# A change to a kernel

A Trainium2 kernel in raw Bass. Each change is traced through the code before it is run; then its result is given, and at the end why.

## The inputs

From the reference program:

~~~python
kernel_name = 'mk_seq_postln_d1_jaxref_r4_2717a1'
~~~

The reference program's inputs, by name, type and shape:

~~~text
L0_attn_x: float32 [16, 1024, 256]
L0_attn_Wq: float32 [256, 256]
L0_attn_bq: float32 [256]
L0_attn_Wk: float32 [256, 256]
L0_attn_bk: float32 [256]
L0_attn_Wv: float32 [256, 256]
L0_attn_bv: float32 [256]
L0_attn_Wo: float32 [256, 256]
L0_attn_bo: float32 [256]
L0_ffn_W1: float32 [1024, 256]
L0_ffn_b1: float32 [1024]
L0_ffn_W2: float32 [256, 1024]
L0_ffn_b2: float32 [256]
~~~

## The kernel

This version passes the check below. Parts that the changes do not touch are left out, as marked.

~~~python
import numpy as np
import concourse.bass as bass
from concourse import mybir
from contextlib import ExitStack
B, S, D = 16, 1024, 256
H, HD = 16, 16
F = 1024
P = 128
G = 4
HG = H // G
TQ = S // G
TL = TQ // P
TT = S // P
KC = D // P
FT = F // P
# ... lines 16 to 18 left out
VW = HD + 1
PARTS = 2
TERMS = 3
ROWS = TERMS * HD
# ... lines 23 to 29 stand in the diff
EPS = 1e-5
# ... lines 31 to 45 stand in the diff
    batch, quarter = (b + 1, g + 2) if g < 2 else (b + 2, g - 2)
# ... lines 47 to 60 stand in the diff
def maximum_tiles(b, g, n, last):
    before = 4 * (STEPS - MAX_AHEAD)
    if b == g == 0 and n < before:
        return 0, 1, FIRST_TILES[n]
# ... lines 65 to 67 left out
    at = (n + 4 * MAX_AHEAD) % (4 * STEPS)
    return b + (g + ahead) // G, (g + ahead) % G, [(at, at)]
def in_first_unit():
    before = 4 * (STEPS - MAX_AHEAD)
    parts, at = [], 0
# ... lines 73 to 78 left out
        parts.append(tiles)
    return parts
FIRST_TILES = in_first_unit()
# ... lines 82 to 88 stand in the diff
    for quarter in range(G + 1):
        for step in END_STEPS.split(", "):
            kind, name = step.strip().split(" ", 1)
            at = quarter if kind == "new" else quarter - 1
            if 0 <= at < G:
                yield kind, at, name
def wait_used(engine, semaphore, count):
    if count > 0:
        engine.wait_ge(semaphore, count)
def build(nc, x, xt, wqk, bqk, wv, bvc, wo, bo, w1, b1, w2, b2, rope, ident, out):
# ... lines 99 to 103 left out
    AX = mybir.AxisListType
    qk_d = nc.dram_tensor("qk_parts", (B, 2, D, PARTS, S), fp32).ap()
# ... lines 106 to 108 left out
    m_d = nc.dram_tensor("maxima", (B, G, MROWS, HG * S), fp32).ap()
    with ExitStack() as ctx:
        def sb(name, shape, dt=fp32):
            return ctx.enter_context(nc.sbuf_tensor(name, shape, dt))
        def pb(name, shape):
            return ctx.enter_context(nc.psum_tensor(name, shape, fp32))
        def sem(name):
            return ctx.enter_context(nc.semaphore(name))
        id_sb = sb("id_sb", [P, P])
# ... lines 118 to 121 left out
        wo_sb = sb("wo_sb", [P, KC, D])
# ... lines 123 to 140 left out
        v_st = sb("v_st", [P, G, TL, HG, VW])
        qa = [sb(f"qa{i}", [P, HALF, S], fp32r) for i in range(RING)]
        ka = [sb(f"ka{i}", [P, HALF, S], fp32r) for i in range(RING)]
        v_sb = [sb(f"v_sb{i}", [P, TT, HG, VW]) for i in range(2)]
# ... lines 145 to 152 stand in the diff
        rden = sb("rden", [P, H * TQ // P])
        att_t = sb("att_t", [P, KC, TQ])
        xn = sb("xn", [P, TL, D])
        xb = sb("xb", [P, TL, D])
# ... lines 157 to 167 left out
        st2 = sb("st2", [P, TL, 6])
        mv2 = sb("mv2", [P, TL, 2])
        ve2 = sb("ve2", [P, TL])
        rstd2 = sb("rstd2", [P, TL])
# ... lines 172 to 184 stand in the diff
            xn_loaded xb_done h1b_done y2_done stats2_done moments2_done var2_done rstd2_done centred res_done out_stored""".split()
        s = {n: sem(n) for n in names}
        qk_loaded = [sem(f"qk_loaded{i}") for i in range(RING)]
        v_loaded = [sem(f"v_loaded{i}") for i in range(2)]
        at_stored = [sem(f"at_stored{i}") for i in range(QH)]
        def upto(b, g, each, n):
            return b * (G * each) + (g * each + n)
# ... lines 192 to 196 left out
            return ((b * G + g) // RING + 1) * 16 * QK_DMAS
        def operand(ring, b, g, j, rows):
            base = j // HALF * UPPER
# ... lines 200 to 206 stand in the diff
        def half_of(tokens, half):
            return tokens[:, :].rearrange("p (k h i) -> p k h i", h=2, i=UPPER)[:, :, half, :]
        def table_of(g):
            return (cs_sb[:, i, g * TQ:(g + 1) * TQ].unsqueeze(1).broadcast_to([P, 2, TQ]) for i in range(2))
        def rotate_even(wait, engine, b, g):
            cos, sin = table_of(g)
            wait_used(wait, s["roped"], upto(b, g, 2, 0))
            wait_used(wait, s["parts_done"], upto(b, g, 1, 0))
            wait.wait_ge(s["even_taken"], upto(b, g, 1, 1))
            engine.tensor_tensor(rot[:, :, 0, :], ev_sb[:, :, :], cos, ALU.mult).then_inc(s["products"], 1)
            engine.tensor_tensor(rot[:, :, 1, :], ev_sb[:, :, :], sin, ALU.mult).then_inc(s["products"], 1)
        def rotate_odd(wait, engine, b, g):
            tt = engine.tensor_tensor
            cos, sin = table_of(g)
            wait.wait_ge(s["odd_taken"], upto(b, g, 1, 1))
            tt(os_[:, :, :], od_sb[:, :, :], sin, ALU.mult).then_inc(s["products"], 1)
            tt(oc[:, :, :], od_sb[:, :, :], cos, ALU.mult).then_inc(s["products"], 1)
            wait.wait_ge(s["products"], upto(b, g, 4, 4))
# ... lines 225 to 227 left out
            tt(rot[:, :, 0, :], rot[:, :, 0, :], os_[:, :, :], ALU.subtract).then_inc(s["roped"], 1)
            tt(rot[:, :, 1, :], rot[:, :, 1, :], oc[:, :, :], ALU.add).then_inc(s["roped"], 1)
        def split(wait, engine, b, g):
            tt = engine.tensor_tensor
            wait.wait_ge(s["roped"], upto(b, g, 2, 2))
            tt(parts[:, :, :, 1, :], rot[:, :, :, :], parts[:, :, :, 0, :], ALU.subtract).then_inc(s["parts_done"], 1)
        @block.sync
        def _(sp):
            def proj_in(b, g):
                wait_used(sp, s["xt_low"], upto(b, g, 1, 0))
                sp.dma_start(xt_sb[:, :, :], xt[b].rearrange("(c p) t -> p c t", p=P)[:, :, g * TQ:(g + 1) * TQ]
                             ).then_inc(s["xt_loaded"], 16)
            def proj_out(b, g):
                sp.wait_ge(s["v_taken"], upto(b, g, 1, 1))
                sp.dma_start(v_d[b].rearrange("g p n -> p g n")[:, :, g * TL * HG * VW:(g + 1) * TL * HG * VW],
                             v_st[:, :, :, :, :].rearrange("p g t h c -> p g (t h c)")).then_inc(s["v_stored"], 16)
                sp.wait_ge(s["parts_done"], upto(b, g, 1, 1))
                for i in range(2):
                    sp.dma_start(
                        qk_d[b, i].rearrange("(p e) a t -> p (e a) t", e=2)[:, :, g * TQ:(g + 1) * TQ],
                        parts[:, i].rearrange("p e a t -> p (e a) t").bitcast(fp32)).then_inc(s["parts_stored"], 16)
            def load_qk(b, g):
# ... lines 250 to 252 left out
                wait_used(sp, s["s2_ready"], upto(b, g, HG * STEPS, (1 - RING) * HG * STEPS))
                for i, ring, order in ((1, ka, K_PARTS), (0, qa, Q_PARTS)):
                    rows = qk_d[b, i, g * HG * HD:(g + 1) * HG * HD].rearrange("(u h r) a t -> u a r h t", u=2, r=HD)
                    for half in range(2):
                        for n, a in enumerate(order):
                            base = half * UPPER + n * HD
                            sp.dma_start(ring[slot_of(b, g)][base:base + HD, :, :].bitcast(fp32), rows[half, a]
                                         ).then_inc(qk_loaded[slot_of(b, g)], 16)
            def load_v(b, g):
# ... lines 262 to 270 stand in the diff
                                 m_d[b, g][:, half * HALF * S:(half + 1) * HALF * S]).then_inc(s["m_loaded"], 16)
            def store_attention(b, g, qh):
                sp.wait_ge(s["o_taken"], upto(b, g, QH, qh + 1))
# ... lines 274 to 278 left out
            def attention_in(b, g):
                heads = at_d[b].rearrange("g (j c) s -> (g j) c s", c=P // HG)[:, :, g * TQ:(g + 1) * TQ]
                sp.wait_ge(at_stored[g // QH], upto(b, G, 16, 0))
                sp.dma_start(den[:, :], heads[:, HD, :].rearrange("h (t c) -> h t c", c=H * TQ // P)).then_inc(s["den_loaded"], 16)
                wait_used(sp, s["att_done"], upto(b, g, 1, 0))
                for c in range(KC):
                    sp.dma_start(ao[:, c, :], heads[c * H // KC:(c + 1) * H // KC, 0:HD, :]).then_inc(s["o_loaded"], 16)
                sp.wait_ge(s["recip_done"], upto(b, g, 1, 1))
                sp.dma_start(rd_d[b, g].rearrange("h (t c) -> (h t) c", c=H * TQ // P), rden[:, :]).then_inc(s["rd_stored"], 16)
# ... lines 288 to 295 left out
            def unit(b, g, tail, last, first, tail_before):
                proj = projected(b, g)
# ... lines 298 to 303 left out
                if not (last and g == G - 1):
                    load_v(b + (g + 1) // G, (g + 1) % G)
                if tail if g else tail_before:
# ... lines 307 to 323 stand in the diff
            proj_in(0, 0)
            sp.dma_start(wqk_raw.rearrange("p (c i e m) -> p c i e m", c=KC, i=2, e=2), wqk).then_inc(s["weights_loaded"], 16)
            sp.dma_start(bqk_sb[:, :, :], bqk).then_inc(s["weights_loaded"], 16)
            sp.dma_start(wv_raw.rearrange("p (c f) -> p c f", c=KC), wv.rearrange("(c p) f -> p c f", p=P)).then_inc(s["weights_loaded"], 16)
# ... lines 328 to 332 left out
            sp.dma_start(id_sb[:, :], ident).then_inc(s["consts_loaded"], 16)
            sp.dma_start(wo_sb[:, :, :], wo.rearrange("(c p) f -> p c f", p=P)).then_inc(s["consts_loaded"], 16)
# ... lines 335 to 341 left out
            sp.wait_ge(s["rows_set"], 2 * RING)
# ... lines 343 to 363 left out
        def _(pe):
            halves = [0]
            def in_halves(banks, terms, phase, first=True, last=True, turn=0):
                if phase == 1:
                    pe.wait_ge(s["halves_done"], halves[0])
                for n, pair in enumerate(terms):
                    for half in range(2):
                        out_ = half ^ phase ^ turn
                        stationary, moving = pair[out_]
                        rows = slice(half * UPPER, (half + 1) * UPPER)
                        done = nc.tensor.matmul(banks[out_], stationary[rows], moving[rows],
                                                start=(first and phase == 0 and n == 0),
                                                stop=(last and phase == 1 and n == len(terms) - 1))
                if phase == 0:
# ... lines 378 to 385 stand in the diff
                        wait_used(pe, s[what], n)
                terms = []
                for c in range(KC):
                    for wp, xp in ((0, 0), (1, 0), (0, 1)):
                        if kind == "v":
# ... lines 391 to 406 stand in the diff
                    elif name == "f0":
                        pe.wait_ge(s["t4_taken"], upto(b, g, 2, 2))
# ... lines 409 to 415 stand in the diff
                    for n in range(KC * TL):
                        for half in range(2):
                            rows = slice(half * UPPER, (half + 1) * UPPER)
                            last = nc.tensor.transpose(banks[half][:, n * UPPER:(n + 1) * UPPER],
                                                       h1[rows, n % TL, n // TL * P:(n // TL + 1) * P], id_sb[rows, rows])
# ... lines 421 to 429 stand in the diff
                             for c in range(KC) for part in range(2)]
                    last = in_halves(banks, terms, phase)
                    ready, free = "f_ready", [("f_taken", upto(b, g, FT // 2, n + 1))]
                else:
                    terms = [[(hid_r[part][:, f, tl * P:(tl + 1) * P], w2_sb[:, f, :]) for tl in range(TL)]
# ... lines 435 to 441 stand in the diff
            def whole(job_, *args):
                for phase in range(2):
                    free = job_(*args[:3], phase, *args[3:])
                return free
            def maximum(b, g, tiles):
                for at, n in tiles:
# ... lines 448 to 468 stand in the diff
                if n == 0:
                    pe.wait_ge(s["m_loaded"], upto(b, g, 32, 32))
                wait_used(pe, s["exp_done"], upto(b, g, HG * STEPS, n + 1 - SC_BANKS))
                nc.tensor.matmul(sc[upto(b, g, HG * STEPS, n) % SC_BANKS][:, :], operand(ka, b, g, j, ROWS + MROWS)[:, tt * P:(tt + 1) * P],
# ... lines 473 to 475 left out
            def weigh(b, g, st_):
# ... lines 477 to 481 left out
                pe.wait_ge(s["exp_done"], upto(b, g, HG * STEPS, HG * (st_ + 1)))
                if tt == 0:
                    wait_used(pe, s["o_taken"], upto(b, g, QH, qh))
                for j in range(HG):
                    last = nc.tensor.matmul(ob[32 * j:32 * j + VW, :], v_sb[g % 2][:, tt, j, :], prob[st_ % 2][:, j, :],
                                            start=(tt == 0), stop=(tt == TT - 1))
                last.then_inc(s["pv_done"], 1)
            def weigh_before(b, g, st_, first):
                if st_ > 0:
                    weigh(b, g, st_ - 1)
                elif not (first and g == 0):
# ... lines 493 to 505 stand in the diff
                            free = run(job_, 0, free)
                        scores(b, g, st_, 1, tiles[1])
                        if not job_:
                            weigh_before(b, g, st_, first)
                        scores(b, g, st_, 2, tiles[2])
                        if job_:
                            free = run(job_, 1, free)
# ... lines 513 to 515 left out
            pe.wait_ge(s["ones_set"], 1)
            pe.wait_ge(s["weights_low"], 2)
            free = []
            for g in range(G):
                for name in ("e", "o", "v"):
                    free = whole(proj_job, 0, g, name, free)
            pe.wait_ge(s["v_taken"], G)
            pe.wait_ge(s["abs_summed"], 2)
# ... lines 524 to 532 stand in the diff
            pe.wait_ge(s["consts_loaded"], 96)
            pe.wait_ge(s["bias_spread"], KC)
            pe.wait_ge(s["thr_half"], 1)
# ... lines 536 to 543 stand in the diff
            batch(1)
            for b in range(2, B - 2):
                batch(b)
# ... lines 547 to 549 left out
            pe.wait_ge(s["exp_done"], B * G * HG * STEPS)
            pe.wait_ge(s["s1_taken"], B * G * NS1)
            pe.wait_ge(s["o_taken"], B * G * QH)
            frees = {job[0].name: [("t6_taken", upto(B - 1, 0, TL, 0))]}
            for kind, g, name in end_steps():
                if name[0] in "tfg" and name[1].isdigit():
                    bank = banks_of(name, True)[0].name
                    frees[bank] = whole(tail_job, B - 1, g, name, frees.get(bank, []), True)
        @block.scalar
        def _(act):
            def exps(b, g, st_, j):
                n = 4 * st_ + j
                act.wait_ge(s["s2_ready"], upto(b, g, HG * STEPS, n + 1))
# ... lines 563 to 566 left out
            def take_outputs(b, g, qh):
                act.wait_ge(s["pv_done"], upto(b, g, STEPS, (qh + 1) * TT))
                wait_used(act, at_stored[qh], upto(b, g, 16, 0))
                nc.scalar.activation(at_st[qh][:, :], ob[:, :], ACT.Copy).then_inc(s["o_taken"], 1)
            def split_x(b, g):
                act.wait_ge(s["xt_loaded"], upto(b, g, 16, 16))
# ... lines 573 to 578 stand in the diff
                    for tl in range(TL):
                        done = nc.scalar.activation(
                            v_st[:, :, tl, :, 0:HD],
# ... lines 582 to 588 stand in the diff
                for i in range(2):
                    done = nc.scalar.activation((ev_sb, od_sb)[eo][:, i, :], job[i][:, 0:TQ], ACT.Identity,
                                                bias=bqk_sb[:, i, eo:eo + 1], scale=(Q_SCALE, 1.0)[i])
                done.then_inc(s[full + "_taken"], 1)
            def tail_job(b, g, name, end=False):
                banks = banks_of(name, end)
# ... lines 595 to 599 left out
                if name[0] == "f":
                    n = int(name[1])
                    act.wait_ge(s["f_ready"], upto(b, g, FT // 2, n + 1))
                    wait_used(act, s["hid_low"], upto(b, g, FT // 2, n - 1))
# ... lines 604 to 608 left out
            def batch(b, tail=True, first=False):
                for g in range(G):
                    for st_ in range(STEPS):
                        exps(b, g, st_, 0)
                        if st_ == TT + 1:
                            take_outputs(b, g, 0)
                        if st_ == 1 and not (first and g == 0):
# ... lines 616 to 622 stand in the diff
                        exps(b, g, st_, 3)
                        if st_ == SECOND_SPLIT_STEP:
                            for at in projected(b, g)[1:]:
# ... lines 626 to 630 left out
            for w, raw in ((wqk_r, wqk_raw), (wv_r, wv_raw)):
                high = w[0][:, :, :, :, :].rearrange("p c i e m -> p (c i e m)") if w is wqk_r else (
                    w[0][:, :, :].rearrange("p c f -> p (c f)"))
                nc.scalar.activation(high, raw, ACT.Copy).then_inc(s["weights_high"], 1)
            nc.scalar.activation(bqk_sb[:, 0, :], bqk_sb[:, 0, :], ACT.Copy, scale=Q_SCALE).then_inc(s["bias_scaled"], 1)
            split_x(0, 0)
            act.wait_ge(s["ones_set"], 1)
# ... lines 638 to 659 left out
        def _(dve):
            def maximum(b, g, tiles):
                for at, n in tiles:
                    j, qt, kh = tile_of(n)
# ... lines 664 to 687 stand in the diff
                    dve.wait_ge(s["stats" + tag], upto(b, g, TL, tl))
                nc.vector.bn_stats(stats[:, tl, :], src[:, tl, :]).then_inc(s["stats" + tag], 1)
            def moments_of(b, g, stats, moments, var, tag):
                nc.vector.bn_aggr(moments[:, 0, :], stats[:, 0, :]).then_inc(s["moments" + tag], 1)
                dve.wait_ge(s["moments" + tag], upto(b, g, TL, 1))
                dve.wait_ge(s["stats" + tag], upto(b, g, TL, 2))
                nc.vector.tensor_scalar(var[:, 0:1], moments[:, 0, 1:2], EPS, None, ALU.add).then_inc(s["var" + tag], 1)
                nc.vector.bn_aggr(moments[:, 1, :], stats[:, 1, :]).then_inc(s["moments" + tag], 1)
                dve.wait_ge(s["moments" + tag], upto(b, g, TL, 2))
                nc.vector.tensor_scalar(var[:, 1:2], moments[:, 1, 1:2], EPS, None, ALU.add).then_inc(s["var" + tag], 1)
            def take_low_parts(b, g):
                for half in range(2):
                    dve.wait_ge(s["t4_high"], upto(b, g, 2, half + 1))
                    nc.vector.tensor_tensor(half_of(h1_t[1], half), job[half][:, 0:TQ].rearrange("p (k i) -> p k i", i=UPPER),
                                            half_of(h1_t[0], half), ALU.subtract).then_inc(s["t4_taken"], 1)
# ... lines 703 to 711 left out
            def first_norm(b, g, step):
                if step is None:
                    return
                kind, tl = step.split()[0], int(step.split()[-1])
# ... lines 716 to 722 left out
            def second_norm(b, g, step, end=False):
                if step is None:
                    return
                kind, tl = step.split()[0], int(step.split()[-1])
                if kind == "sum":
                    wait_used(dve, s["out_stored"], upto(b, g, 16, 0))
                    add_residual(b, g, tl, "t6", "h1b_done", h1b, y2, banks_of("g3", end))
                elif kind == "stats":
                    statistics(b, g, tl, "t6_taken", y2, st2, "2_done")
                else:
                    moments_of(b, g, st2, mv2, ve2, "2_done")
            def batch(b, tail=True, last=False, tail_before=True):
                for g in range(G):
                    nxt = not (last and g == G - 1)
                    before = b - 1 + (g - 1) // G, (g - 1) % G
                    for st_ in range(STEPS):
                        for part in range(4):
                            maximum(*maximum_tiles(b, g, 4 * st_ + part, last))
                            if part == 3 and nxt and st_ == STEPS - MAX_AHEAD - 1:
                                combine(b + (g + 1) // G, (g + 1) % G)
                            if tail if g else tail_before:
# ... lines 744 to 761 stand in the diff
            nc.vector.memset(v_st[:, :, :, :, :].rearrange("p g t h c -> p (g t h c)"), 1.0)
            nc.vector.memset(ones[:, :], 1.0).then_inc(s["ones_set"], 1)
            for n, (w, raw) in enumerate(((wqk_r, wqk_raw), (wv_r, wv_raw))):
                high, low = (part[:, :, :, :, :].rearrange("p c i e m -> p (c i e m)") if n == 0 else
                             part[:, :, :].rearrange("p c f -> p (c f)") for part in w)
                dve.wait_ge(s["weights_high"], n + 1)
                nc.vector.tensor_tensor(low, raw, high, ALU.subtract).then_inc(s["weights_low"], 1)
            dve.wait_ge(s["ones_set"], 1)
# ... lines 770 to 778 left out
            nc.vector.tensor_scalar(thr[:, 0, :], thr[:, 1, :], 0.5, None, ALU.mult).then_inc(s["thr_half"], 1)
            dve.wait_ge(s["thr_half"], 2)
            nc.vector.tensor_scalar(thr[:, 1, :], thr[:, 0, :], -1.0, None, ALU.mult).then_inc(s["thresholds_set"], 1)
            dve.wait_ge(s["thresholds_set"], 1)
            for i, w in enumerate((w1_sb, w2_sb)):
                raw = prob[i][:, :, :].rearrange("p h q -> p (h q)")
                below = hid_r[0][:, :, :].rearrange("p f t -> p (f t)")
                if i:
                    dve.wait_ge(s["ternary_done"], i)
                nc.vector.tensor_scalar(below, raw, thr[:, 1, i:i + 1], None, ALU.is_lt).then_inc(s["signs_done"], 1)
# ... lines 789 to 800 stand in the diff
                nc.vector.tensor_scalar(y2[:, c, 0:P], ones[:, :], bvc_sb[:, c:c + 1], None, ALU.mult
# ... lines 802 to 809 stand in the diff
                batch(b)
            batch(B - 2)
            batch(B - 1, last=True)
            for step in SECOND_NORM.values():
                second_norm(B - 2, G - 1, step)
            for kind, g, name in end_steps():
                if kind == "after":
                    second_norm(B - 1, g, name, True)
                elif name == "recip 0":
                    if g > 0:
# ... lines 820 to 826 stand in the diff
            def add_bias(b, g, src_done, n, src, bias, dst, used, done):
                pool.wait_ge(s[src_done], n)
                wait_used(pool, s[used], upto(b, g, TL, 0))
                for tl in range(TL):
                    last = nc.gpsimd.tensor_tensor(dst[:, tl, :], src[:, tl, :], bias[:, :], ALU.add)
                last.then_inc(s[done], 1)
# ... lines 833 to 840 left out
            def power(b, g, var, dst, tag):
                pool.wait_ge(s["var" + tag], upto(b, g, TL, TL))
                nc.gpsimd.tensor_tensor(dst[:, :], var[:, :], half_sb[:, :], ALU.pow).then_inc(s["rstd" + tag], 1)
            def split_hidden(b, g, n):
                pool.wait_ge(s["f_taken"], upto(b, g, FT // 2, n + 1))
                two = slice(2 * n, 2 * n + 2)
                nc.gpsimd.tensor_copy(hid_r[0][:, two, :], hid[n % 2][:, :, :]).then_inc(s["hid_high"], 1)
                pool.wait_ge(s["hid_high"], upto(b, g, FT // 2, n + 1))
                nc.gpsimd.tensor_tensor(hid_r[1][:, two, :], hid[n % 2][:, :, :], hid_r[0][:, two, :], ALU.subtract
                                        ).then_inc(s["hid_low"], 1)
            def normalise(b, g):
                pool.wait_ge(s["o_loaded"], upto(b, g, KC * 16, KC * 16))
                pool.wait_ge(s["rd_loaded"], upto(b, g, KC * 16, KC * 16))
                wait_used(pool, s["t3_ready"], upto(b, g, 1, 0))
                nc.gpsimd.tensor_tensor(att_t[:, :, :], ao[:, :, :], ar[:, :, :], ALU.mult).then_inc(s["att_done"], 1)
# ... lines 856 to 864 left out
            def finish_second_norm(b, g):
# ... lines 866 to 871 left out
                nc.gpsimd.tensor_tensor(y2[:, :, :], y2[:, :, :], rstd2[:, :].unsqueeze(2).broadcast_to(each), ALU.mult
                                        ).then_inc(s["res_done"], 1)
            def unit(b, g, tail, tail_before):
# ... lines 875 to 898 stand in the diff
                    split_x(*at)
                if prepared(b, g)[0] >= 0:
                    normalise(*prepared(b, g))
# ... lines 902 to 904 left out
            nc.gpsimd.memset(half_sb[:, :], -0.5).then_inc(s["powers_set"], 1)
            pool.wait_ge(s["powers_set"], 1)
            for i in range(2 * RING):
                base = i % 2 * UPPER
                nc.gpsimd.memset(ka[i // 2][base + ROWS - HD:base + UPPER, :, :].bitcast(fp32), 1.0).then_inc(s["rows_set"], 1)
                pool.wait_ge(s["rows_set"], i + 1)
# ... lines 911 to 915 left out
            pool.wait_ge(s["powers_set"], 1)
            pool.wait_ge(s["bias_folded"], 1)
# ... lines 918 to 936 left out
def rope_table():
# ... lines 938 to 940 left out
    table = np.stack([np.cos(angle), np.sin(angle)], axis=1)
    scale = np.array([HD ** -0.5, 1.0], np.float32)
    table = table[:, :, None, :] * scale[None, None, :, None]
    return np.ascontiguousarray(np.tile(table, (H, 1, 1, 1)).astype(np.float32))
def kernel(**inputs):
# ... lines 946 to 971 left out
    args = [nc.dram_tensor(n, v.shape, mybir.dt.from_np(v.dtype), kind="ExternalInput").ap() for n, v in arrays.items()]
    args.append(nc.dram_tensor("out", (B, S, D), mybir.dt.float32, kind="ExternalOutput").ap())
# ... lines 974 to 976 left out
~~~

## The check

Each version is built for the chip and then run in the instruction-level simulator with its race detector on. The run must end, and the outputs must be finite and agree with the reference within bounds. A version can fail by a data race, a semaphore race, a deadlock, NaN or inf, wrong values, a read of memory that it has not written, or a refusal by the build. The simulator fills memory that was never written with NaN and refuses most reads of bytes that still belong to an earlier tile.

## Change 1, to the kernel above

~~~diff
--- before.py
+++ after.py
@@ -23,7 +23,8 @@
 MROWS = 2
 UPPER = P // 2
 RING = 3
-SC_BANKS = 3
+SC_BANKS = 2
+MS_BANKS = 3
 HALF = HG // 2
 Q_PARTS = [0, 0, 1]
 K_PARTS = [0, 1, 0]
@@ -31,15 +32,15 @@
 Q_SCALE = HD ** -0.5
 NS1 = HG * TT * 2
 MAX_AHEAD = 8
-PROJ_JOBS = [{2: "e", 3: "o", 4: "v"}, {10: "e", 11: "o", 12: "v"}]
-TAIL_JOBS = {1: "t3", 6: "t4", 7: "f0", 9: "f1", 10: "f2", 11: "f3", 12: "g0", 13: "g1", 14: "g2", 15: "g3"}
-MX_STEP = 8
+PROJ_JOBS = {1: [{2: "e0", 3: "e1", 4: "o0", 5: "o1", 11: "v"}],
+             2: [{2: "e", 3: "o", 4: "v"}, {9: "e", 10: "o", 11: "v"}]}
+TAIL_JOBS = {0: "t3a", 1: "t3b", 6: "t4", 7: "f0", 8: "f1", 9: "f2", 10: "f3", 12: "g0", 13: "g1", 14: "g2", 15: "g3"}
 SPLIT_STEP = 13
 SECOND_SPLIT_STEP = 6
-RECIP_AT = (13, 1)
+RECIP_AT = (11, 3)
 FIRST_NORM = {(2, 1): "stats 0", (2, 3): "stats 1", (3, 1): "moments 0"}
 SECOND_NORM = {(0, 0): "sum 0", (0, 1): "sum 1", (0, 2): "stats 0", (0, 3): "stats 1", (1, 1): "moments 0"}
-LOW_MAXIMA_AT = (8, 2)
+MAXIMA_AT = {(8, 0): "turn", (8, 1): "high", (8, 2): "low"}
 def projected(b, g):
     if b == 0 and g < 2:
         return [(1, 2 * g), (1, 2 * g + 1)]
@@ -47,14 +48,13 @@
     return [] if batch >= B else [(batch, quarter)]
 def projected_next(b, g):
     return projected(b + (g + 1) // G, (g + 1) % G)[:1]
-def job_at(b, g, step, tail, maxima):
-    for at, table in zip(projected(b, g), PROJ_JOBS):
+def job_at(b, g, step, tail):
+    found = projected(b, g)
+    for at, table in zip(found, PROJ_JOBS.get(len(found), [])):
         if step in table:
             return "proj", at, table[step]
     if tail and step in TAIL_JOBS:
         return "tail", (b - 1, g), TAIL_JOBS[step]
-    if maxima and step == MX_STEP:
-        return "mx", (b + (g + 1) // G, (g + 1) % G), "mx"
     return None
 def prepared(b, g):
     return (b - (g < G - 1), (g + 1) % G)
@@ -82,7 +82,7 @@
 def tile_of(n):
     k, upper = n // 4, n % 4 < 2
     return HALF * upper + k // TT, k % TT, n % 2
-END_STEPS = """new recip 0, new t3, old f0, new sum 0, old f1, new sum 1, new stats 0, old f2, new stats 1, new moments 0, old f3,
+END_STEPS = """new recip 0, new t3a, new t3b, old f0, new sum 0, old f1, new sum 1, new stats 0, old f2, new stats 1, new moments 0, old f3,
                old g0, old g1, old g2, old g3, new t4, after sum 0, after sum 1, after stats 0, after stats 1,
                after moments 0""".replace("\n", " ")
 def end_steps():
@@ -145,8 +145,9 @@
         prob = [sb(f"prob{i}", [P, HG, NQ]) for i in range(2)]
         at_st = [sb(f"at_st{i}", [P, NQ]) for i in range(QH)]
         mxp = sb("mxp", [P, 2, HG * TT])
-        mx = sb("mx", [P, P])
-        nm = sb("nm", [HG * TT, MROWS, P], fp32r)
+        mx = sb("mx", [P, HG * TT])
+        mxt = sb("mxt", [P, HG * TT])
+        nm = sb("nm", [P, MROWS, HG * TT], fp32r)
         ao = sb("ao", [P, KC, TQ])
         ar = sb("ar", [P, KC, TQ])
         den = sb("den", [P, H * TQ // P])
@@ -172,13 +173,14 @@
         wqk_raw = rot[:, :, :, :].rearrange("p i a t -> p (i a t)")
         wv_raw = os_[:, :, :].rearrange("p i t -> p (i t)")
         sc = [pb(f"sc{i}", [P, NQ]) for i in range(SC_BANKS)]
-        ms = [pb(f"ms{i}", [P, 512]) for i in range(2)]
+        ms = [pb(f"ms{i}", [P, 512]) for i in range(MS_BANKS)]
         ob = pb("ob", [P, NQ])
         job = [pb(f"job{i}", [P, 512]) for i in range(2)]
+        free_banks = sc + ms
         names = """weights_loaded weights_high weights_low xt_high xt_low rope_loaded bias_scaled bias_spread bias_ready bias_folded consts_loaded w1_loaded w2_loaded abs_summed sums_ready thresholds_set thr_half signs_done ternary_done
-            ones_set mx_set halves_done rows_set powers_set xt_loaded even_ready even_taken odd_ready odd_taken v_ready v_taken roped products
+            ones_set halves_done rows_set powers_set xt_loaded even_ready even_taken odd_ready odd_taken v_ready v_taken roped products
             rotated parts_done parts_stored v_stored
-            m_stored m_loaded s1_ready s1_taken max_done mx_ready high_done mx_taken
+            m_stored m_loaded s1_ready s1_taken max_done mx_turned high_done mx_taken
             s2_ready exp_done pv_done o_taken ob_zero
             o_loaded den_loaded recip_done rd_stored rd_loaded att_done t3_ready t3_taken y_done stats_done moments_done
             var_done rstd_done h1_centred h1_done t4_ready t4_taken f_ready f_taken hid_high hid_low t4_high t6_ready t6_taken
@@ -200,7 +202,7 @@
             return ring[slot_of(b, g)][base:base + rows, j % HALF, :]
         def banks_of(name, end):
             if end and name[0] == "f":
-                return ((sc[0], sc[1]), (sc[2], ms[1]))[int(name[1]) % 2]
+                return ((sc[0], sc[1]), (ms[2], ms[1]))[int(name[1]) % 2]
             if end and name[0] == "g":
                 return ms[0], ob
             return job
@@ -262,9 +264,11 @@
                 sp.dma_start(v_sb[g % 2][:, :, :, :].rearrange("p t h c -> p (t h c)"), v_d[b, g]
                              ).then_inc(v_loaded[g % 2], 16)
             def move_maxima(b, g):
-                sp.wait_ge(s["mx_taken"], upto(b, g, 2, 2))
-                sp.dma_start(m_d[b, g].rearrange("m (r c) -> r m c", c=P), nm[:, :, :].bitcast(fp32)).then_inc(s["m_stored"], 16)
-                sp.wait_ge(s["m_stored"], upto(b, g, 16, 16))
+                sp.wait_ge(s["mx_taken"], upto(b, g, 1, 1))
+                for m in range(MROWS):
+                    sp.dma_start(m_d[b, g, m].rearrange("(r q c) -> q r c", q=P // 32, c=32), nm[:, m, :].bitcast(fp32)
+                                 ).then_inc(s["m_stored"], 16)
+                sp.wait_ge(s["m_stored"], upto(b, g, 32, 32))
                 for half in range(2):
                     base = half * UPPER + ROWS
                     sp.dma_start(qa[slot_of(b, g)][base:base + MROWS, :, :].rearrange("p h t -> p (h t)").bitcast(fp32),
@@ -307,17 +311,19 @@
                     tail_out(b - 1 + (g - 1) // G, (g - 1) % G)
                 if prepared(b, g)[0] >= 0:
                     tail_in(*prepared(b, g))
-                if proj:
+                if len(proj) > 1:
                     proj_out(*proj[0])
-                for at in projected_next(b, g):
+                for at in projected_next(b, g)[:0 if len(proj) > 1 else 1]:
                     proj_in(*at)
                 if not (last and g == G - 1):
                     move_maxima(b + (g + 1) // G, (g + 1) % G)
                 store_attention(b, g, 0)
                 if prepared(b, g)[0] >= 0:
                     attention_in(*prepared(b, g))
-                if len(proj) > 1:
-                    proj_out(*proj[1])
+                for at in proj[-1:]:
+                    proj_out(*at)
+                for at in projected_next(b, g)[:1 if len(proj) > 1 else 0]:
+                    proj_in(*at)
             def batch(b, tail=True, last=False, first=False, tail_before=True):
                 for g in range(G):
                     unit(b, g, tail, last, first, tail_before)
@@ -378,8 +384,9 @@
                     halves[0] += 1
                     done.then_inc(s["halves_done"], 1)
                 return done
-            def proj_job(b, g, kind, phase, bank_free):
-                if phase == 0:
+            def proj_job(b, g, name, phase, bank_free):
+                kind, begins, ends = name[0], name[1:] != "1", name[1:] != "0"
+                if phase == 0 and begins:
                     if kind == "e":
                         pe.wait_ge(s["xt_low"], upto(b, g, 1, 1))
                     for what, n in bank_free:
@@ -391,16 +398,18 @@
                             terms.append([(xt_r[xp][:, c, i * P:(i + 1) * P], wv_r[wp][:, c, :]) for i in range(2)])
                         else:
                             terms.append([(wqk_r[wp][:, c, i, "eo".index(kind), :], xt_r[xp][:, c, :]) for i in range(2)])
-                last = in_halves([bank[:, 0:TQ] for bank in job], terms, phase)
+                if not (begins and ends):
+                    terms = terms[0:3] if begins else terms[3:6]
+                last = in_halves([bank[:, 0:TQ] for bank in job], terms, phase, begins, ends, int(not begins))
                 full = {"e": "even", "o": "odd", "v": "v"}[kind]
-                if phase == 0:
+                if phase == 0 or not ends:
                     return bank_free
                 last.then_inc(s[full + "_ready"], 1)
                 return [(full + "_taken", upto(b, g, 1, 1))]
             def tail_job(b, g, name, phase, bank_free, end=False):
                 banks = [bank[:, 0:TQ] for bank in banks_of(name, end)]
                 if phase == 0:
-                    if name == "t3":
+                    if name == "t3a":
                         pe.wait_ge(s["att_done"], upto(b, g, 1, 1))
                     elif name == "t4":
                         pe.wait_ge(s["h1_done"], upto(b, g, 1, 1))
@@ -409,7 +418,8 @@
                     elif name[0] == "g":
                         pe.wait_ge(s["hid_low"], upto(b, g, FT // 2, int(name[1]) + 1))
                     for what, n in bank_free:
-                        wait_used(pe, s[what], n)
+                        if name != "t3b":
+                            wait_used(pe, s[what], n)
                 if name == "t4":
                     if phase == 1:
                         return bank_free
@@ -421,9 +431,10 @@
                     last.then_inc(s["t4_ready"], 1)
                     return [("t4_taken", upto(b, g, 2, 2))]
                 n = int(name[1])
-                if name == "t3":
-                    terms = [[(att_t[:, c, tl * P:(tl + 1) * P], wo_sb[:, c, :]) for tl in range(TL)] for c in range(KC)]
-                    last = in_halves(banks, terms, phase)
+                if name in ("t3a", "t3b"):
+                    c = "ab".index(name[2])
+                    terms = [[(att_t[:, c, tl * P:(tl + 1) * P], wo_sb[:, c, :]) for tl in range(TL)]]
+                    last = in_halves(banks, terms, phase, c == 0, c == KC - 1, c)
                     ready, free = "t3_ready", [("t3_taken", upto(b, g, TL, TL))]
                 elif name[0] == "f":
                     terms = [[(w1_sb[:, c, f * P:(f + 1) * P], h1_t[part][:, c * TQ:(c + 1) * TQ]) for f in (2 * n, 2 * n + 1)]
@@ -435,7 +446,7 @@
                              for f in (2 * n, 2 * n + 1) for part in range(2)]
                     last = in_halves(banks, terms, phase, n == 0, n == FT // 2 - 1, n % 2)
                     ready, free = "t6_ready", [("t6_taken", upto(b, g, TL, TL))]
-                if phase == 0 or name in ("g0", "g1", "g2"):
+                if phase == 0 or name in ("t3a", "g0", "g1", "g2"):
                     return [] if name[0] == "g" else bank_free
                 last.then_inc(s[ready], 1)
                 return free
@@ -448,21 +459,10 @@
                     j, qt, kh = tile_of(n)
                     if at == 0:
                         pe.wait_ge(qk_loaded[slot_of(b, g)], loads_of(b, g))
-                    pe.wait_ge(s["s1_taken"], upto(b, g, NS1, at - 1))
-                    nc.tensor.matmul(ms[at % 2][:, :], operand(qa, b, g, j, ROWS)[:, qt * P:(qt + 1) * P],
+                    wait_used(pe, s["s1_taken"], upto(b, g, NS1, at + 1 - MS_BANKS))
+                    nc.tensor.matmul(ms[upto(b, g, NS1, at) % MS_BANKS][:, :], operand(qa, b, g, j, ROWS)[:, qt * P:(qt + 1) * P],
                                      operand(ka, b, g, j, ROWS)[:, kh * 512:(kh + 1) * 512], start=True, stop=True
                                      ).then_inc(s["s1_ready"], 1)
-            def transpose_maxima(b, g, name, phase, bank_free):
-                if phase == 1:
-                    return bank_free
-                for what, n in bank_free:
-                    wait_used(pe, s[what], n)
-                pe.wait_ge(s["max_done"], upto(b, g, 1, 1))
-                for half in range(2):
-                    rows = slice(half * UPPER, (half + 1) * UPPER)
-                    last = nc.tensor.transpose(job[half][:, 0:UPPER], mx[rows, :], id_sb[rows, rows])
-                last.then_inc(s["mx_ready"], 1)
-                return [("mx_taken", upto(b, g, 2, 2))]
             def scores(b, g, st_, j, tiles):
                 qh, tt = st_ // TT, st_ % TT
                 n = 4 * st_ + j
@@ -493,13 +493,13 @@
                     weigh(b + (g - 1) // G, (g - 1) % G, STEPS - 1)
             def run(job_, phase, free):
                 stage, at, name = job_
-                return {"mx": transpose_maxima, "proj": proj_job, "tail": tail_job}[stage](*at, name, phase, free)
+                return {"proj": proj_job, "tail": tail_job}[stage](*at, name, phase, free)
             def batch(b, tail=True, last=False, first=False):
-                free = [("mx_taken", upto(b, 0, 2, 2))] + ([("t6_taken", upto(b, 0, TL, -G * TL))] if tail else [])
+                free = [("bias_folded", 1)] + ([("t6_taken", upto(b, 0, TL, -G * TL))] if tail else [])
                 for g in range(G):
                     nxt = not (last and g == G - 1)
                     for st_ in range(STEPS):
-                        job_ = job_at(b, g, st_, tail, nxt)
+                        job_ = job_at(b, g, st_, tail)
                         tiles = [maximum_tiles(b, g, 4 * st_ + n, last) for n in range(4)]
                         scores(b, g, st_, 0, tiles[0])
                         if job_:
@@ -524,9 +524,9 @@
             nc.tensor.matmul(job[0][:, 0:2], ones[:, :], asum[:, :], start=True, stop=True).then_inc(s["sums_ready"], 1)
             pe.wait_ge(qk_loaded[0], loads_of(0, 0))
             for n in range(NS1):
-                wait_used(pe, s["s1_taken"], n + 1 - SC_BANKS)
+                wait_used(pe, s["s1_taken"], n + 1 - len(free_banks))
                 j, qt, kh = tile_of(n)
-                nc.tensor.matmul(sc[n % SC_BANKS][:, :], operand(qa, 0, 0, j, ROWS)[:, qt * P:(qt + 1) * P],
+                nc.tensor.matmul(free_banks[n % len(free_banks)][:, :], operand(qa, 0, 0, j, ROWS)[:, qt * P:(qt + 1) * P],
                                  operand(ka, 0, 0, j, ROWS)[:, kh * 512:(kh + 1) * 512], start=True, stop=True
                                  ).then_inc(s["s1_ready"], 1)
             pe.wait_ge(s["s1_taken"], NS1)
@@ -536,8 +536,6 @@
             for c in range(KC):
                 last = nc.tensor.matmul(job[0][:, 0:D], y2[:, c, 0:P], wo_sb[:, c, :], start=(c == 0), stop=(c == KC - 1))
             last.then_inc(s["bias_ready"], 1)
-            pe.wait_ge(s["mx_set"], 1)
-            transpose_maxima(0, 0, "mx", 0, [("bias_folded", 1)])
             pe.wait_ge(s["ternary_done"], 2)
             pe.wait_ge(s["rows_set"], 2 * RING)
             batch(0, tail=False, first=True)
@@ -573,6 +571,8 @@
                 wait_used(act, s["v_ready"], upto(b, g, 1, 0))
                 nc.scalar.activation(xt_r[0][:, :, :], xt_sb[:, :, :], ACT.Copy).then_inc(s["xt_high"], 1)
             def proj_job(b, g, name):
+                if name in ("e0", "o0"):
+                    return
                 if name == "v":
                     act.wait_ge(s["v_ready"], upto(b, g, 1, 1))
                     wait_used(act, s["v_stored"], upto(b, g, 16, 0))
@@ -582,7 +582,7 @@
                             job[tl][:, 0:D].rearrange("p (g h c) -> p g h c", g=G, h=HG), ACT.Copy)
                     done.then_inc(s["v_taken"], 1)
                     return
-                eo = "eo".index(name)
+                eo = "eo".index(name[0])
                 full = ("even", "odd")[eo]
                 act.wait_ge(s[full + "_ready"], upto(b, g, 1, 1))
                 wait_used(act, s["products"], upto(b, g, 4, 0))
@@ -616,7 +616,7 @@
                             take_outputs(b + (g - 1) // G, (g - 1) % G, 1)
                         exps(b, g, st_, 1)
                         exps(b, g, st_, 2)
-                        job_ = job_at(b, g, st_, tail, False)
+                        job_ = job_at(b, g, st_, tail)
                         if job_:
                             stage, at, name = job_
                             {"proj": proj_job, "tail": tail_job}[stage](*at, name)
@@ -664,24 +664,25 @@
                     if at == 0:
                         wait_used(dve, s["max_done"], upto(b, g, 1, 0))
                     dve.wait_ge(s["s1_ready"], upto(b, g, NS1, at + 1))
-                    nc.vector.reduce_max(mxp[:, kh, j * TT + qt:j * TT + qt + 1], ms[at % 2][:, :], AX.X
+                    nc.vector.reduce_max(mxp[:, kh, j * TT + qt:j * TT + qt + 1], ms[upto(b, g, NS1, at) % MS_BANKS][:, :], AX.X
                                          ).then_inc(s["s1_taken"], 1)
             def combine(b, g):
                 dve.wait_ge(s["s1_taken"], upto(b, g, NS1, NS1))
-                wait_used(dve, s["mx_ready"], upto(b, g, 1, 0))
-                nc.vector.tensor_tensor(mx[:, 0:HG * TT], mxp[:, 0, :], mxp[:, 1, :], ALU.max).then_inc(s["max_done"], 1)
-            def take_maxima(b, g):
-                dve.wait_ge(s["mx_ready"], upto(b, g, 1, 1))
-                wait_used(dve, s["m_stored"], upto(b, g, 16, 0))
-                for half in range(2):
-                    nc.vector.tensor_scalar(nm[:, 0, half * UPPER:(half + 1) * UPPER], job[half][0:HG * TT, 0:UPPER], -1.0, None,
-                                            ALU.mult).then_inc(s["high_done"], 1)
-            def take_low_maxima(b, g):
-                for half in range(2):
-                    dve.wait_ge(s["high_done"], upto(b, g, 2, half + 1))
-                    queries = slice(half * UPPER, (half + 1) * UPPER)
-                    nc.vector.scalar_tensor_tensor(out=nm[:, 1, queries], in0=job[half][0:HG * TT, 0:UPPER], scalar=-1.0,
-                                                   in1=nm[:, 0, queries], op0=ALU.mult, op1=ALU.subtract).then_inc(s["mx_taken"], 1)
+                wait_used(dve, s["mx_turned"], upto(b, g, 1, 0))
+                nc.vector.tensor_tensor(mx[:, :], mxp[:, 0, :], mxp[:, 1, :], ALU.max).then_inc(s["max_done"], 1)
+            def take_maxima(b, g, part):
+                if part == "turn":
+                    dve.wait_ge(s["max_done"], upto(b, g, 1, 1))
+                    wait_used(dve, s["mx_taken"], upto(b, g, 1, 0))
+                    nc.vector.transpose(mxt[:, :], mx[:, :]).then_inc(s["mx_turned"], 1)
+                elif part == "high":
+                    dve.wait_ge(s["mx_turned"], upto(b, g, 1, 1))
+                    wait_used(dve, s["m_stored"], upto(b, g, 32, 0))
+                    nc.vector.tensor_scalar(nm[:, 0, :], mxt[:, :], -1.0, None, ALU.mult).then_inc(s["high_done"], 1)
+                elif part == "low":
+                    dve.wait_ge(s["high_done"], upto(b, g, 1, 1))
+                    nc.vector.scalar_tensor_tensor(out=nm[:, 1, :], in0=mxt[:, :], scalar=-1.0, in1=nm[:, 0, :],
+                                                   op0=ALU.mult, op1=ALU.subtract).then_inc(s["mx_taken"], 1)
             def statistics(b, g, tl, src_done, src, stats, tag):
                 dve.wait_ge(s[src_done], upto(b, g, TL, tl + 1))
                 if tl:
@@ -744,18 +745,16 @@
                                 second_norm(*before, SECOND_NORM.get((st_, part)))
                             if tail:
                                 first_norm(b - 1, g, FIRST_NORM.get((st_, part)))
-                            if nxt and (st_, part) == LOW_MAXIMA_AT:
-                                take_low_maxima(b + (g + 1) // G, (g + 1) % G)
+                            if nxt:
+                                take_maxima(b + (g + 1) // G, (g + 1) % G, MAXIMA_AT.get((st_, part)))
                             if (st_, part) == RECIP_AT and prepared(b, g)[0] >= 0:
                                 invert(*prepared(b, g))
-                            job_ = job_at(b, g, st_, tail, nxt)
-                            if part == (1 if job_ and job_[2] == "mx" else 2) and job_:
+                            job_ = job_at(b, g, st_, tail)
+                            if part == 2 and job_:
                                 stage, at, name = job_
-                                if stage == "mx":
-                                    take_maxima(*at)
-                                elif name == "t4":
+                                if name == "t4":
                                     take_low_parts(*at)
-                                elif name == "t3":
+                                elif name == "t3b":
                                     first_norm(*at, "sum 0")
                                     first_norm(*at, "sum 1")
             nc.vector.memset(ob[:, :], 0.0).then_inc(s["ob_zero"], 1)
@@ -789,12 +788,10 @@
                 dve.wait_ge(s["signs_done"], i + 1)
                 nc.vector.scalar_tensor_tensor(out=w[:, :, :].rearrange("p c f -> p (c f)"), in0=raw, scalar=thr[:, 0, i:i + 1], in1=below,
                                                op0=ALU.is_gt, op1=ALU.subtract).then_inc(s["ternary_done"], 1)
-            nc.vector.memset(mx[:, :], 0.0).then_inc(s["mx_set"], 1)
-            dve.wait_ge(s["mx_set"], 1)
             for n in range(NS1):
                 j, qt, kh = tile_of(n)
                 dve.wait_ge(s["s1_ready"], n + 1)
-                nc.vector.reduce_max(mxp[:, kh, j * TT + qt:j * TT + qt + 1], sc[n % SC_BANKS][:, :], AX.X).then_inc(s["s1_taken"], 1)
+                nc.vector.reduce_max(mxp[:, kh, j * TT + qt:j * TT + qt + 1], free_banks[n % len(free_banks)][:, :], AX.X).then_inc(s["s1_taken"], 1)
             combine(0, 0)
             dve.wait_ge(s["consts_loaded"], 96)
             for c in range(KC):
@@ -802,8 +799,8 @@
                                         ).then_inc(s["bias_spread"], 1)
             dve.wait_ge(s["bias_ready"], 1)
             nc.vector.tensor_tensor(bo_sb[:, :], job[0][:, 0:D], bo_sb[:, :], ALU.add).then_inc(s["bias_folded"], 1)
-            take_maxima(0, 0)
-            take_low_maxima(0, 0)
+            for part in MAXIMA_AT.values():
+                take_maxima(0, 0, part)
             batch(0, tail=False, tail_before=False)
             batch(1, tail_before=False)
             for b in range(2, B - 2):
@@ -820,7 +817,7 @@
                         invert(B - 1, g)
                 elif name == "t4":
                     take_low_parts(B - 1, g)
-                elif kind == "new" and name != "t3":
+                elif kind == "new" and not name.startswith("t3"):
                     first_norm(B - 1, g, name)
         @block.gpsimd
         def _(pool):
@@ -875,24 +872,23 @@
                 proj = projected(b, g)
                 if tail if g else tail_before:
                     finish_second_norm(b - 1 + (g - 1) // G, (g - 1) % G)
-                for at in proj[:1]:
-                    rotate_even(pool, nc.gpsimd, *at)
                 if tail:
                     finish_first_norm(b - 1, g)
                 for at in proj[:1]:
+                    rotate_even(pool, nc.gpsimd, *at)
                     rotate_odd(pool, nc.gpsimd, *at)
                 for at in proj[1:]:
                     split_x(*at)
-                for at in proj[:1]:
-                    split(pool, nc.gpsimd, *at)
-                for at in proj[1:]:
+                    split(pool, nc.gpsimd, *proj[0])
                     rotate_even(pool, nc.gpsimd, *at)
                     rotate_odd(pool, nc.gpsimd, *at)
+                if tail:
+                    for n in range(FT // 2):
+                        split_hidden(b - 1, g, n)
+                for at in proj[-1:]:
                     split(pool, nc.gpsimd, *at)
                 if tail:
                     sum_h1(b - 1, g)
-                    for n in range(FT // 2):
-                        split_hidden(b - 1, g, n)
                 if prepared(b, g)[0] >= 0:
                     sum_x(*prepared(b, g))
                 for at in projected_next(b, g):
~~~

### Trace

1. The diff, in order.
- Constants: `SC_BANKS` 3→2, new `MS_BANKS = 3`; `PROJ_JOBS` keyed by projection count, with `e0/e1/o0/o1`; `TAIL_JOBS` moves `t3` (step 1) to `t3a` (0) and `t3b` (1), and f1–f3 to steps 8–10; `RECIP_AT`, `MAXIMA_AT`.
- `job_at` loses the `mx` job; `END_STEPS` gets t3a and t3b.
- SBUF: `mx` [128,32], new `mxt` [128,32], `nm` [128,2,32] fp32r.
- PSUM: sc 2, ms 3, ob 1, job 2; semaphore `mx_turned` replaces `mx_ready`, and `mx_set` goes; `banks_of` uses `ms[2]`.
- SP: `move_maxima` issues two stores (32 per unit); `proj_out` and `proj_in` move.
- PE: split projections and t3; `ms` bank by global index mod 3; `transpose_maxima` removed; initial `free` is `bias_folded`; the prologue rotates over `free_banks`.
- ACT: skips e0 and o0.
- DVE: three-part `take_maxima` with a Vector transpose; sums attached to `t3b`.
- Pool: reordered unit.

2. PSUM: 2+3+1+2 = 8 banks of 2 KiB, which is exactly the 8 per partition. SBUF shrinks for `mx` and grows by 128 B for `mxt`; `nm` goes from 1024 to 256 B per partition. Space closes.

3. Maxima layout. With HG·TT = 32, `mx[q, c]` holds c = j·8+qt. The Trainium skill's page on VectorE says its transpose works on independent 32×32 blocks, so `mxt[32k+c, i] = mx[32k+i, c]`. The store view `"(r q c) -> q r c"` with q=4, c=32 has partition 32q+r and address 128r+32q+c. Substituting r = j·8+qt gives j·1024 + qt·128 + token, the required order. Shapes [4,32,32] against [128,32] have equal element order, as `ao[:, c, :]` (128×256) has against 8×16×256. Does anyone read `mx` columns 32–127, once zeroed by the removed memset? They no longer exist. Layout closes.

4. Maxima semaphores. `combine` waits on `mx_turned` of the previous unit; "turn" waits on `max_done` and on the previous `mx_taken`; "high" waits on `mx_turned` and `m_stored` ≥ 32·units; "low" waits on `high_done`. SP waits `mx_taken` ≥ unit+1, then `m_stored` ≥ 32·(unit+1), the full sum of both stores. Combine sits at (7,3) and the parts at (8,0..2), so order holds. In the prologue all previous-unit counts are 0.

5. `ms` rotation. For global tile N the bank is N%3, with wait `s1_taken` ≥ N−2, meaning tile N−3 is taken. N=64: bank 1, wait 62. DVE reads `upto(b, g, NS1, at) % MS_BANKS`, the same bank. The prologue: n=5 waits 1, and n=63 on bank 3 waits 59. Closed.

6. Scores with two banks: n waits `exp_done` ≥ n−1 (as global counts). ACT issues exps 0, 1, 2, then the job, then exp 3. PE's job phase 1 follows score 2, which needs exp 0 only; score 3 needs exp 1. No cycle there.

7. Split jobs. e0: `begins` true, `ends` false, terms 0–2, turn 0. e1: terms 3–5, turn 1, start never set, stop at its end. Phase 1 of e0 sends row half h to bank h^1, and e1's phase 0 with turn 1 sends h to h^1 as well; e1's phase 1 waits `halves_done`. Row tiles therefore never overlap in one bank. t3a/t3b likewise. Both parts return or pass the right `free` list.

8. Does batch 1's first job, t3a of unit (1,0), follow the last `v` of batch 0 now that `mx` is gone? Its list is `bias_folded` and `t6_taken` ≥ 0, which says nothing of `v_taken`. However `scores(1,0,0,0)` before it waits `exp_done` ≥ 255, an ACT instruction after that step-11 copy. The Trainium skill calls ScalarE strict FIFO, so the copy is finished. Closed.

9. Who supplies `free` for t3a in later units? `g3` of the previous unit returns `("t6_taken", upto(b, g, TL, TL))`. For unit (1,1) that is tail (0,0): `t6_taken` ≥ 2. Phase 0 of t3a executes it, since `if name != "t3b":` holds. Its place on PE at step 0 is:
 `scores(b, g, st_, 0, tiles[0])`, then `if job_: free = run(job_, 0, free)`, then `scores(b, g, st_, 1, tiles[1])`.
 Before the change t3 was at step 1, after all four step-0 tiles.

10. Who increments `t6_taken` to 2? DVE's second norm: `(0, 0): "sum 0", (0, 1): "sum 1"`, one increment per sum; the following statistics wait `t6_taken` at tl+1, and TL is 2. In the DVE loop each part begins with `maximum(*maximum_tiles(b, g, 4 * st_ + part, last))` and only then reaches `second_norm`.

11. Run unit (1,1), step 0. `tail if g` is true, and `before` is (0,0).
 - Part 0: n=0 gives at=32 of unit (1,2). PE issues tile 32 with score 0, DVE takes it and runs sum 0: `t6_taken` = 1.
 - Part 1: n=1 gives at=33. DVE waits `s1_ready` ≥ upto(1,2,64,34).
 - PE can issue tile 33 only from `tiles[1]`, given to score 1, after t3a's wait for `t6_taken` ≥ 2.
 - Sum 1 stands behind tile 33's maximum in DVE's queue.
 PE waits for DVE and DVE waits for PE.

12. Could something break the cycle? Could tile 33 be issued sooner? Part of `scores` and of `maximum_tiles` is left out, but `scores(…, 0, …)` receives only `tiles[0]`, and the printed return for this case is one pair `[(at, at)]`. The other early form, `FIRST_TILES`, applies only at b=g=0. Could the wait be absent? `wait_used` skips only counts ≤ 0; unit (1,0) has 0 and gets by, unit (1,1) has 2. Could DVE overtake? Its queue is in order. The cycle stands on every schedule.

13. Remaining places. Pool: first norm now precedes rotations whose inputs come from ACT steps 3 and 5, before t4 at step 6; `split_hidden` follows and f2 needs only `hid_low` 1, so no cycle. SP: one-projection `proj_out` after `attention_in` (recip at 11,3) and before the next unit's loads. Two-projection units only occur in batch 0, without tails. The end phase issues t3a and t3b back to back, and `ms[2]` is covered by the full `s1_taken` wait. Pool's end lines are left out.

14. Weighing: layouts, banks and new semaphores hold, and batch 0 and unit (1,0) show no earlier fault. At unit (1,1) step 0, t3a's bank wait sits ahead of a maximum tile that DVE must consume before freeing that bank. The forecast is a deadlock, certain from the printed lines.

Verdict before the run: it deadlocks (chance of passing: 3 in 100).

### Result

The version deadlocked.

~~~text
DeadlockException: Deadlock detected!
simulate(): machine quiescent with 50 timeline(s) still parked — deadlock:
  core 0 I-331: parked on SemWait { wait: SyncWait { sync_type: semaphore, id: 147, ant_name: Some("o_taken"), wait_mode: sem_ge_imm, wait_value: Some(10), wait_reg: None }, receive_overhead_ns: 0 }
  core 0 I-41679: parked on SemWait { wait: SyncWait { sync_type: semaphore, id: 144, ant_name: Some("s2_ready"), wait_mode: sem_ge_imm, wait_value: Some(322), wait_reg: None }, receive_overhead_ns: 8 }
  core 0 I-53542: parked on SemWait { wait: SyncWait { sync_type: semaphore, id: 138, ant_name: Some("s1_ready"), wait_mode: sem_ge_imm, wait_value: Some(418), wait_reg: None }, receive_overhead_ns: 7 }
  core 0 I-5923: parked on SemWait { wait: SyncWait { sync_type: semaphore, id: 172, ant_name: Some("t6_taken"), wait_mode: sem_ge_imm, wait_value: Some(2), wait_reg: None }, receive_overhead_ns: 29 }
[cut]
~~~

## Trying a fix

Step 11 found this fault. PE's parked `t6_taken` wait for 2 is t3a's bank wait in unit (1,1). DVE's `s1_ready` wait for 418 is upto(1,2,64,34), tile 33, ahead of sum 1. ACT's `s2_ready` 322 follows from the missing score 1. The message is cut. Sum 1 must precede tile 33's wait.

~~~diff
--- before.py
+++ after.py
@@ -739,9 +739,9 @@
                     for st_ in range(STEPS):
                         for part in range(4):
+                            if tail if g else tail_before:
+                                second_norm(*before, SECOND_NORM.get((st_, part)))
                             maximum(*maximum_tiles(b, g, 4 * st_ + part, last))
                             if part == 3 and nxt and st_ == STEPS - MAX_AHEAD - 1:
                                 combine(b + (g + 1) // G, (g + 1) % G)
-                            if tail if g else tail_before:
-                                second_norm(*before, SECOND_NORM.get((st_, part)))
                             if tail:
                                 first_norm(b - 1, g, FIRST_NORM.get((st_, part)))
~~~

DVE now runs sum 0, tile 32, sum 1 and only then waits for tile 33. Both sums read what g3 left at step 15, so `t6_taken` reaches 2 and t3a proceeds. Counts, banks and space stay the same. The first sum now also gates tile 32, but its inputs come from the previous unit. The remaining risk is a later fault in batches 1 to 15 or the end phase, which this deadlock hid; passing is likely. Chance of passing: 80 in 100.

The patched version passed the check.

The pass confirms that the cycle is gone in the simulator and that it hid no further fault there; the patched version was not run on a chip. The patch cures the fault and keeps t3a at step 0. It gives up some freedom in DVE's queue: in steps 0 and 1 the sums, the statistics and the moments now each precede their part's maximum tile, where the cycle asked only for sum 1 before tile 33.

## Why change 1 failed

The rule that decides the case is in the code's own waits: a bank wait on PE may not stand ahead of a matmul that DVE must consume before it reaches the instruction releasing the bank. Before the change t3 ran at step 1, so PE had issued all four step-0 tiles before it waited for the two sums. The Trainium skill's PSUM page calls VectorE's queue a strict FIFO and says that matmuls start and complete in program order, so a chip would hang too (not run).

The trace in hindsight. The forecast was right, with the right cause; step 11 decided it.

Step 12 leaned on `scores` and `maximum_tiles`, partly left out; the message settles both, since PE stopped before tile 33 and that tile belongs to unit (1,2). Step 13 left Pool's end lines open. The failing run stopped before them; the patched version completes with them, under the simulator. No second fault was named.

To carry over. When a PE job moves earlier in a software-pipelined loop, list what PE still has to issue before the awaited DVE increment, taking DVE's queue in program order. A bank wait must not precede a matmul that the bank's releasing instruction is queued behind.
